# A change to a kernel

A Trainium2 kernel in raw Bass. Each change is traced through the code before it is run; then its result is given, and at the end why.

## The kernel

This version passes the check below. Parts that the changes do not touch are left out, as marked.

~~~python
import concourse.bass as bass
from concourse import mybir
from contextlib import ExitStack
FP32 = mybir.dt.float32
INT32 = mybir.dt.int32
UINT32 = mybir.dt.uint32
ALU = mybir.AluOpType
ACT = mybir.ActivationFunctionType
AX = mybir.AxisListType
P = 128
B, T, H = 64, 128, 128
G = 4
NG = B // G
GW = G * T
EPS = 1e-5
DENOM_EPS = 1e-8
ADJ_EPS = 1e-6
E1, F1 = 8, 256
C1 = F1 // P
HEADS = 8
HD = H // HEADS
HP = 32
HC = P // HP
NC = HEADS // HC
E2, F2 = 8, 512
C2 = F2 // P
E3, F3 = 32, 32
C3 = E3 * F3 // P
EC3 = E3 // C3
SPARSITY = 0.01
NEVER = -2.0 ** 100
CAPACITY = float(-(-B * T * 5 // (4 * E1)))
STEPS = 8
def pipelined(eng, n, parts):
    depth = max(lag for lag, _ in parts)
    first = depth + 2 + depth % 2
    def one(j):
        for lag, emit in parts:
            if 0 <= j - lag < n:
                emit(j - lag, (j - lag) % 2, (j - lag) // 2)
    for j in range(first):
        one(j)
    with eng.Fori(first // 2, n // 2) as half:
        for u in range(2):
            for lag, emit in parts:
# ... lines 46 to 55 stand in the diff
    in_turn(n, [(lag, lambda i, emit=emit: emit(i, i % 2, i // 2)) for lag, emit in parts])
def reused(eng, sem, i, lag, per=1):
    if isinstance(i, int) and i < lag:
        return
    eng.wait_ge(sem, (i - (lag - 1)) * per)
def program(nc, a, out):
    ctx = ExitStack()
    with ctx:
        def sb(name, shape, dt=FP32):
            return ctx.enter_context(nc.sbuf_tensor(name, shape, dt))
        layers = [ExitStack()]
        def layer():
            layers.pop().close()
            layers.append(ExitStack())
        def lb(name, shape, dt=FP32):
            return layers[0].enter_context(nc.sbuf_tensor(name, shape, dt))
        held = []
        def release():
            if held:
                nc.clear_and_free_semaphores(held)
                nc.all_engine_barrier()
                held.clear()
        def sems(phase, names):
            release()
            held.extend(nc.alloc_semaphore(name=f"{phase}_{n}") for n in names.split())
            return type("Signals", (), dict(zip(names.split(), held)))
        X = sb("X", [P, B * H])
        AT = sb("AT", [P, B * T])
        FEAT = sb("FEAT", [P, B * T])
        AUX = sb("AUX", [P, B * T + B])
        EXP = sb("EXP", [P, 6144])
        BANKS = ctx.enter_context(nc.psum_tensor("BANKS", [P, 8, 512], FP32))
        PS = [BANKS[:, k, :] for k in range(8)]
        ident = sb("ident", [P, P])
        ones = sb("ones", [P, P])
        iota8 = sb("iota8", [P, 8])
        mhalf = sb("mhalf", [P, G])
        epsilon = sb("epsilon", [P, G])
        STAGE = sb("STAGE", [P, 2, GW])
        STATS = sb("STATS", [P, 2, G, 6])
        MV = sb("MV", [P, 2, G, 2])
        RS = sb("RS", [P, 2, 5, G])
        STATSB = sb("STATSB", [P, 2, G, 6])
        MVB = sb("MVB", [P, 2, G, 2])
        RSB = sb("RSB", [P, 2, 2, G])
        WA = sb("WA", [P, 2, GW])
        WB = sb("WB", [P, 2, GW])
        WC = sb("WC", [P, 2, GW])
        WD = sb("WD", [P, 2, GW])
        WC2 = sb("WC2", [P, 2, GW])
        WF = sb("WF", [P, 2, GW])
        WE = sb("WE", [P, 2, GW])
        GATES = sb("GATES", [P, 2, B])
        POS = sb("POS", [P, 2, B], INT32)
        def cols(t, i, w=GW, at=0, n=None):
            n = w if n is None else n
            return t[:, i * w + at:i * w + at + n] if isinstance(i, int) else t[:, bass.ds(i * w + at, n)]
        def tile(t, k):
            return t[:, k * T:(k + 1) * T]
        weights = {}
        w_shapes = dict(rel=(H, H), root=(H, H), g0=(H, 1), be0=(H, 1), b0=(H, 1))
        def weight(name, shape, src, eng, sem):
            weights[name] = lb("w_" + name, shape)
            eng.dma_start(weights[name][:], src).then_inc(sem, 16)
        def column(v):
            return v.rearrange("(p a) -> p a", a=1)
        setup = type("Signals", (), {n: ctx.enter_context(nc.semaphore("setup_" + n)) for n in ("zero", "const", "load")})
        def wait_apart(eng, sem, value):
            value = value if isinstance(value, int) else eng.to_reg(value)
            eng.wait_ge(setup.const, 1)
            eng.wait_ge(sem, value)
        def statistics(v, i, par, stats, mv, s_raw, s_mv):
            for k in range(G):
                last = v.bn_stats(stats[:, par, k, :], cols(X, i, GW, k * H, H))
            last.then_inc(s_raw, 1)
            wait_apart(v, s_raw, i + 1)
            for k in range(G):
                last = v.bn_aggr(mv[:, par, k, :], stats[:, par, k, :])
            last.then_inc(s_mv, 1)
        def inverse_deviation(pool, i, par, mv, rs, s_mv, s_var, s_rstd):
# ... lines 136 to 163 left out
        s = sems("l0", "later in0 in1 adjT_ps adjT raw mv var pw rstd r2 xn x1 h_ps hT hw_ps hw conv relu back x2 "
# ... lines 165 to 176 left out
        with nc.Block() as block:
            @block.sync
            def _(sp):
# ... lines 180 to 184 left out
                unrolled(NG, [(0, load)])
# ... lines 186 to 194 left out
            def _(v):
                def stats(i, par, half):
                    wait_apart(v, (s.in0, s.in1)[par], 32 * half + 32)
                    statistics(v, i, par, STATS, MV, s.raw, s.mv)
                def norm(i, par, half):
# ... lines 200 to 217 left out
                unrolled(NG, [(0, stats), (1, norm), (3, add), (1, plain)])
            @block.gpsimd
            def _(pool):
# ... lines 221 to 238 left out
                unrolled(NG, [(0, dev), (3, dev2)])
            FEAT_v = FEAT[:].rearrange("p (t b) -> p b t", b=B)
            @block.scalar
            def _(act):
                def relu(i, par, half):
                    act.wait_ge(s.conv, i + 1)
                    reused(act, s.back, i, 2)
                    act.activation(WD[:, par], PS[3], ACT.Relu, bias=W["b0"][:]).then_inc(s.relu, 1)
                def hT(i, par, half):
                    act.wait_ge(s.h_ps, i + 1)
                    reused(act, s.conv, i, 2)
                    act.activation(WB[:, par], PS[1], ACT.Identity, scale=W["g0"][:], bias=W["be0"][:]).then_inc(s.hT, 1)
                def norm2(i, par, half):
# ... lines 252 to 257 left out
                def hw(i, par, half):
                    act.wait_ge(s.hw_ps, i + 1)
                    reused(act, s.conv, i, 2)
# ... lines 261 to 273 left out
                unrolled(NG, [(3, relu), (2, hT), (4, norm2), (2, hw), (0, adjT), (4, xT)])
            @block.tensor
            def _(pe):
# ... lines 277 to 290 left out
                def conv(i, par, half):
# ... lines 292 to 298 left out
                    last.then_inc(s.conv, 1)
# ... lines 300 to 308 left out
                unrolled(NG, [(2, hT), (3, back), (2, project), (0, adjacency), (4, xT), (2, conv)])
# ... lines 310 to 388 left out
        s = sems("l1", "sum inv h_ps x1 raw mv var rstd n1 m1 xn x_ps xT xw_ps xw root_ps root agg mix x2 raw2 mv2 var2 rstd2 n2 m2 xn2 y_ps feat")
# ... lines 390 to 403 left out
        with nc.Block() as block:
# ... lines 405 to 414 left out
            def _(pool):
# ... lines 416 to 431 left out
                unrolled(NG, [(4, dev2), (1, dev)])
            @block.vector
            def _(v):
# ... lines 435 to 462 left out
                unrolled(NG, [(4, mix), (4, add2), (1, add), (3, root)])
            @block.scalar
            def _(act):
# ... lines 466 to 469 left out
                def norm(i, par, half):
# ... lines 471 to 476 left out
                def norm2(i, par, half):
# ... lines 478 to 487 left out
                def feat(i, par, half):
                    act.wait_ge(s.y_ps, i + 1)
                    act.copy(cols(FEAT, i), PS[1]).then_inc(s.feat, 1)
                unrolled(NG, [(3, xT), (2, norm), (5, norm2), (3, xw), (5, feat)])
                act.copy(XM[:], ROWSUM)
            @block.tensor
            def _(pe):
# ... lines 495 to 514 left out
                def feat(i, par, half):
                    pe.wait_ge(s.xn2, i + 1)
                    reused(pe, s.feat, i, 1)
# ... lines 518 to 528 left out
                unrolled(NG, [(3, xT), (3, project), (3, root), (0, hidden), (5, feat), (3, aggregate)])
        s = sems("route", "br lg m nm e sm rs rw ld l1 l2 scl sc m2 nm2 e2 sm2 rs2 rw2 top idx d ed den w1 w2 idf "
# ... lines 531 to 544 left out
        with nc.Block() as block:
# ... lines 546 to 575 left out
            def _(v):
# ... lines 577 to 600 left out
                v.max(R[:, 12, :], R[:, 10, :]).then_inc(s.top, 1)
                v.wait_ge(s.top, 1)
# ... lines 603 to 648 left out
        with nc.Block() as block:
            @block.sync
            def _(sp):
# ... lines 652 to 657 left out
                in_turn(R_W1, [(0, load)])
# ... lines 659 to 673 left out
            def _(pool):
# ... lines 675 to 690 left out
                in_turn(B, [(1, biased), (3, dev), (0, beta)])
            @block.tensor
            def _(pe):
# ... lines 694 to 714 left out
                in_turn(B, [(0, up), (1, down)])
            @block.scalar
            def _(act):
# ... lines 718 to 729 left out
                in_turn(B, [(0, gelu), (1, first)])
            @block.vector
            def _(v):
# ... lines 733 to 737 left out
                def stats(i):
# ... lines 739 to 743 left out
                def norm(i):
# ... lines 745 to 753 left out
                in_turn(B, [(2, aggr), (1, mix), (3, norm), (3, residual), (1, stats)])
# ... lines 755 to 759 left out
        with nc.Block() as block:
            @block.gpsimd
            def _(pool):
# ... lines 763 to 770 left out
                unrolled(NG, [(0, dev)])
            @block.vector
            def _(v):
                def stats(i, par, half):
# ... lines 775 to 783 left out
                unrolled(NG, [(0, stats), (2, bias), (3, values)])
# ... lines 785 to 787 left out
            def _(act):
                def norm(i, par, half):
# ... lines 790 to 798 left out
                unrolled(NG, [(1, xT), (0, norm)])
            @block.tensor
            def _(pe):
# ... lines 802 to 811 left out
                def keep_warm(i, par, half):
# ... lines 813 to 815 left out
                unrolled(NG, [(2, values), (0, keep_warm), (1, xT)])
        s = sems("att", "zero half0 half1 qk_ps qk score top ex pT pTa vp pv inv ot y x1")
# ... lines 818 to 828 left out
        with nc.Block() as block:
# ... lines 830 to 896 left out
            def _(act):
# ... lines 898 to 901 left out
                def exps(i, par, half):
                    reused(act, s.pT, i, 2, 2)
                    for k in range(2):
                        act.wait_ge(s.top, 2 * i + k + 1)
# ... lines 906 to 912 left out
            def _(v):
                def tops(i, par, half):
                    reused(v, s.ex, i, 2, 2)
                    for k in range(2):
                        v.wait_ge(s.score, 2 * i + k + 1)
                        v.tensor_reduce(NEGMAX[:, par, 4 * k:4 * k + 4].rearrange("p (j c) -> p j c", j=2),
                                        BANKS[:, 2 * k:2 * k + 2, 0:NC * T].rearrange("p j (c t) -> p j c t", c=NC),
                                        AX.X, ALU.max, negate=True).then_inc(s.top, 1)
# ... lines 921 to 939 left out
        s = sems("rt2", "w blank ctab raw mv var rstd xn x_ps xT lg_ps lg top idx idf d th w2 oh m ms car rk rb pp pf pos ids "
# ... lines 941 to 951 left out
        OH = lb("OH", [P, NG, G, 2, E2])
        PFA = lb("PFA", [P, NG, G, 2])
# ... lines 954 to 1008 left out
        with nc.Block() as block:
            @block.gpsimd
            def _(pool):
# ... lines 1012 to 1035 left out
                in_turn(NG, [(0, dev), (4, send)])
                for r in range(R_SEND):
                    pool.wait_ge(s_sent[r], 2 * G * 16 * len(range(r, NG, R_SEND)))
# ... lines 1039 to 1042 left out
                in_turn(NT2, [(0, send)])
# ... lines 1044 to 1046 left out
            def _(sp):
# ... lines 1048 to 1071 left out
                for r in range(R_SEND):
                    sp.wait_ge(s_sent[r], 2 * G * 16 * len(range(r, NG, R_SEND)))
                sp.wait_ge(s.ex2_blank, E2 * 16)
                in_turn(NT2, [(0, load)])
            @block.tensor
            def _(pe):
# ... lines 1078 to 1083 left out
                def logits(i):
# ... lines 1085 to 1105 left out
                def rank(i):
# ... lines 1107 to 1116 left out
                def totals(i):
                    if i == NG - 1:
                        pe.matmul(PS[7][:, 0:E2], ones[:], CAR[:, NG % 4, 0, :], start=True, stop=True).then_inc(s.ex2_tot, 1)
                pe.wait_ge(s.w, 16)
                in_turn(NG, [(1, xT), (4, up), (1, logits), (3, rank), (3, totals), (5, down)])
# ... lines 1122 to 1150 left out
                in_turn(NT2, [(0, turn), (1, up), (2, down)])
            @block.scalar
            def _(act):
# ... lines 1154 to 1171 left out
                in_turn(NG, [(1, xT), (1, twin), (2, th), (4, gelu)])
# ... lines 1173 to 1184 left out
                in_turn(NT2, [(0, xT), (1, gelu)])
            @block.vector
            def _(v):
                def stats(i):
                    statistics(v, i, i % 2, STATS, MV, s.raw, s.mv)
                def norm(i):
# ... lines 1191 to 1201 left out
                def top(i):
# ... lines 1203 to 1208 left out
                    last.then_inc(s.top, 1)
                    wait_apart(v, s.top, i + 1)
# ... lines 1211 to 1215 left out
                def choice(i):
# ... lines 1217 to 1236 left out
                def place(i):
# ... lines 1238 to 1249 left out
                def tables(i):
                    if i < NG - 1:
# ... lines 1252 to 1287 left out
                in_turn(NG, [(0, stats), (1, norm), (4, place), (2, top), (3, choice), (6, add), (4, tables)])
# ... lines 1289 to 1297 left out
                def result(t):
# ... lines 1299 to 1305 left out
                for r in range(R_SEND):
                    v.wait_ge(s_sent[r], 2 * G * 16 * len(range(r, NG, R_SEND)))
                in_turn(NT2, [(0, first), (3, result)])
        layer()
        s = sems("l3", "w raw mv var rstd xn x_ps xT sw_ps sw conv x1 raw2 mv2 var2 rstd2 nb xn2 ids twin f_ps f lg_ps lg top "
                 "idx part hot ms car rk rb pp pf pos neg posw dw dws g1 ctab got0 got1 got2 half used blank shift1 sent0 "
# ... lines 1312 to 1354 left out
        NQ = NT3 // 4
# ... lines 1356 to 1386 left out
        with nc.Block() as block:
            @block.gpsimd
            def _(pool):
# ... lines 1390 to 1423 left out
                in_turn(NG, [(0, dev), (2, dev2), (2, clear), (6, send)])
                for r in range(R_SEND3):
                    pool.wait_ge(s_sent3[r], G * 16 * len(range(r, NG, R_SEND3)))
# ... lines 1427 to 1430 left out
                in_turn(NT3, [(0, send)])
                for k in range(RG3):
                    pool.wait_ge(s_out3[k], 4 * 16 * (NQ // RG3))
            @block.sync
            def _(sp):
# ... lines 1436 to 1462 left out
                                         a["L3_ffn_b1"].rearrange("(g e) f -> e g f", e=M3)[e:e + 1]).then_inc(load_e3, 16)
                        sp.dma_start(BT3_G[j:j + M3, :, P:2 * P], a["L3_ffn_b2"].rearrange("(g e) d -> e g d", e=M3)).then_inc(load_e3, 16)
                in_turn(NG, [(0, fetch), (2, later)])
                sp.wait_ge(s.blank, 1 + L3 * 16)
                def load(t):
                    r = sp.value_load(ROWI3[0:1, t:t + 1]).with_bounds(min_val=0, max_val=ROWS3 - P)
                    if t >= R3:
                        sp.wait_ge(s_out3[t // 4 % RG3], 4 * 16 * (t // R3))
                    sp.dma_start(XI3[:, t % R3, :], sent3[bass.ds(r, P), :]).then_inc(s_in3[t % R3], 16)
                sp.wait_ge(s.ex3_zr, 1)
                for e in range(0, L3 // 2):
                    r = sp.value_load(ZROW3[0:1, e:e + 1]).with_bounds(min_val=0, max_val=ROWS3 - P)
                    sp.dma_start(sent3[bass.ds(r, P), :], NONE3[:, e:e + ROW3]).then_inc(s.ex3_blank, 16)
                sp.wait_ge(s.ex3_tab, 2)
                for r in range(R_SEND3):
                    sp.wait_ge(s_sent3[r], G * 16 * len(range(r, NG, R_SEND3)))
                sp.wait_ge(s.ex3_blank, L3 * 16)
                in_turn(NT3, [(0, load)])
            @block.tensor
            def _(pe):
                def keep_warm(i):
                    pe.matmul(BANKS[:, 7, :].rearrange("p (g h) -> p g h", g=G), ident[:], ident[:].unsqueeze(1).to_broadcast([P, G, H]),
                              start=True, stop=True)
                def keep_warm_late(i):
                    if i < NG - 1:
                        keep_warm(i)
                def xT(i):
                    pe.wait_ge(s.xn, i + 1)
                    reused(pe, s.xT, i, 1)
                    transpose4(pe, PS[0], WA[:, i % 2], s.x_ps)
                def support(i):
                    pe.wait_ge(s.xT, i + 1)
                    reused(pe, s.sw, i, 1)
                    for k in range(G):
                        last = pe.matmul(tile(PS[1], k), tile(WB[:, i % 2], k), dw[:], start=True, stop=True)
                    last.then_inc(s.sw_ps, 1)
                def conv(i):
                    bank = PS[2 + i % 2]
                    reused(pe, s.x1, i, 2)
                    pe.matmul(bank.rearrange("p (g h) -> p g h", g=G), ones[0:1, :], b3row[:].unsqueeze(1).to_broadcast([1, G, H]),
                              start=True, stop=False, skip_group_check=True)
                    pe.wait_ge(s.sw, i + 1)
                    for k in range(G):
                        last = pe.matmul(tile(bank, k), cols(AT, i, GW, k * T, T), tile(WC2[:, i % 2], k),
                                         start=False, stop=(k == G - 1), skip_group_check=True)
                    last.then_inc(s.conv, 1)
                def feat(i):
                    pe.wait_ge(s.xn2, i + 1)
                    reused(pe, s.f, i, 1)
                    for k in range(G):
                        last = pe.transpose(tile(PS[4], k), tile(WE[:, i % 2], k), ident[:])
                    last.then_inc(s.f_ps, 1)
                def logits(i):
                    pe.wait_ge(s.f, i + 1)
                    reused(pe, s.idx, i, 1)
                    pe.matmul(PS[5][:, 0:G * E3].rearrange("p (g e) -> p g e", g=G), ones[0:1, :],
                              rbrow[:].unsqueeze(1).to_broadcast([1, G, E3]), start=True, stop=False, skip_group_check=True)
                    for k in range(G):
                        last = pe.matmul(PS[5][:, k * E3:(k + 1) * E3], tile(WF[:, i % 2], k), rw3[:],
                                         start=False, stop=(k == G - 1), skip_group_check=True)
                    last.then_inc(s.lg_ps, 1)
                def rank(i):
                    pe.wait_ge(s.hot, i + 1)
                    if i:
                        pe.wait_ge(s.car, i)
                        pe.wait_ge(s.rb, i)
                    dst = PS[6][:, 0:G * L3]
                    pe.matmul(dst, UPPER3[:], HOT[:, i % 4].rearrange("p g e -> p (g e)"), start=True, stop=False, skip_group_check=True)
                    for k in range(G - 1):
                        rest = HOT[:, i % 4, k, :].unsqueeze(1).to_broadcast([P, G - 1 - k, L3])
                        pe.matmul(PS[6][:, (k + 1) * L3:G * L3].rearrange("p (g e) -> p g e", e=L3), ones[:], rest,
                                  start=False, stop=False, skip_group_check=True)
                    before = CAR3[:, i % 4, :].unsqueeze(1).to_broadcast([P, G, L3])
                    pe.matmul(dst.rearrange("p (g e) -> p g e", e=L3), ones[:], before,
                              start=False, stop=True, skip_group_check=True).then_inc(s.rk, 1)
                pe.wait_ge(s.w, 4 * 16)
                pe.wait_ge(s.dws, 1)
                pe.wait_ge(s.ctab, 2)
                def totals(i):
                    if i == NG - 1:
# ... lines 1543 to 1549 stand in the diff
                pe.transpose(PS[5][0:1, 256:256 + NT3], ROWF3[0:NT3, :], ident[0:NT3, 0:NT3]).then_inc(s.ex3_flip, 1)
                def turn(q):
                    reused(pe, s.ex3_hot, q, 2)
                    pe.wait_ge(s.ex3_xn, q + 1)
                    pe.transpose(OB3[q % 2][:, 0:P], OP3[:, q % 2, :], ident[:])
                    reused(pe, s.ex3_xT, q, 2)
                    transpose4(pe, PS[q % 2], XN3[:, q % 2], s.ex3_t_ps)
                def mask(q):
                    pe.wait_ge(s.ex3_hot, q + 1)
                    pe.wait_ge(s.ex3_w, 8 * (q + 1))
                    reused(pe, s.ex3_hT, q, 2)
                    reused(pe, s.ex3_y, q, 2)
                    for j in range(4):
                        pe.matmul(tile(PS[2 + q % 2], j), BR3[q % 3][:, j, 0:P], OT3[:, q % 2, :],
                                  start=(j == 0), stop=False, skip_group_check=True)
                    pe.matmul(Y3[q % 2].rearrange("p (k h) -> p k h", k=4), OT3[:, q % 2, :], BR3[q % 3][:, :, P:2 * P],
                              start=True, stop=False, skip_group_check=True)
                def up(q):
                    pe.wait_ge(s.ex3_xT, q + 1)
                    for j in range(4):
                        last = pe.matmul(tile(PS[2 + q % 2], j), WR3[q % 3][:, 256 * j:256 * j + P], tile(XT3[:, q % 2], j),
                                         start=False, stop=True, skip_group_check=True)
                    last.then_inc(s.ex3_h_ps, 1)
                def down(q):
                    pe.wait_ge(s.ex3_hT, q + 1)
                    for j in range(4):
                        last = pe.matmul(tile(Y3[q % 2], j), tile(HT3[:, q % 2], j), WR3[q % 3][:, 256 * j + P:256 * j + 2 * P],
                                         start=False, stop=True, skip_group_check=True)
                    last.then_inc(s.ex3_y_ps, 1)
                in_turn(NQ, [(0, turn), (1, mask), (1, up), (2, down)])
            @block.scalar
            def _(act):
                def norm(i):
                    act.wait_ge(s.shift1, i + 1)
                    reused(act, s.x_ps, i, 2)
                    for k in range(G):
                        last = act.activation(tile(WA[:, i % 2], k), cols(X, G * i + k, H), ACT.Identity,
                                              scale=RS[:, i % 2, 1, k:k + 1], bias=NB3[:, i % 2, k:k + 1])
                    last.then_inc(s.xn, 1)
                def xT(i):
                    act.wait_ge(s.x_ps, i + 1)
                    reused(act, s.sw_ps, i, 2)
                    act.copy(WB[:, i % 2], PS[0]).then_inc(s.xT, 1)
                def support(i):
                    act.wait_ge(s.sw_ps, i + 1)
                    reused(act, s.conv, i, 2)
                    act.copy(WC2[:, i % 2], PS[1]).then_inc(s.sw, 1)
                def norm2(i):
                    slot, par = i % R_SEND3, i % 2
                    act.wait_ge(s.nb, i + 1)
                    reused(act, s.f_ps, i, 2)
                    for k in range(G):
                        last = act.activation(tile(WE[:, par], k), cols(X, G * i + k, H), ACT.Identity,
                                              scale=OUTBOX3[:, slot, k, AT_R:AT_R + 1], bias=OUTBOX3[:, slot, k, AT_R + 1:AT_R + 2])
                    last.then_inc(s.xn2, 1)
                    act.copy(OUTBOX3[:, slot, :, AT_X:AT_R], cols(X, i).rearrange("p (k h) -> p k h", k=G)).then_inc(s.twin, 1)
                def feat(i):
# ... lines 1607 to 1613 stand in the diff
                        e = act.value_load(EOFI3[0:1, 4 * q + j:4 * q + j + 1]).with_bounds(min_val=0, max_val=L3 - 1)
                        rows = slice(32 * j, 32 * j + M3)
                        act.copy(BR3[q % 3][rows, j, :], BT3[rows, bass.ds(e * 256, 256)]).then_inc(s.ex3_w, 1)
                        act.copy(WR3[q % 3][:, 256 * j:256 * j + 256], WT3[:, bass.ds(e * 256, 256)]).then_inc(s.ex3_w, 1)
                def units(q):
                    act.wait_ge(s.ex3_h_ps, q + 1)
                    reused(act, s.ex3_y_ps, q, 2)
                    act.activation(HT3[:, q % 2, :], PS[2 + q % 2], ACT.Relu).then_inc(s.ex3_hT, 1)
                act.wait_ge(s.ex3_zr, 1)
                for e in range(L3 // 2, L3):
                    r = act.value_load(ZROW3[0:1, e:e + 1]).with_bounds(min_val=0, max_val=ROWS3 - P)
                    act.dma_start(sent3[bass.ds(r, P), :], NONE3[:, e:e + ROW3]).then_inc(s.ex3_blank, 16)
                act.wait_ge(load_e3, (2 * L3 + 4 * (M3 + 1)) * 16)
                act.wait_ge(s.ex3_tab, 2)
                act.wait_ge(s.none, 5)
                in_turn(NQ, [(2, units), (0, first)])
            @block.vector
            def _(v):
                def combine(i):
                    v.wait_ge(s_got[i % 3], 2 * 16 * (i // 3 + 1))
                    for n in range(2):
                        for k in range(G):
                            b = G * i + k
                            x = cols(X, b, H)
                            last = v.scalar_tensor_tensor(x, GOT[:, i % 3, n, k * H:(k + 1) * H], GATES[:, n, b:b + 1], x,
                                                          ALU.mult, ALU.add)
                        last.then_inc((s.half, s.used)[n], 1)
                        v.wait_ge((s.half, s.used)[n], i + 1)
                def stats(i):
                    statistics(v, i, i % 2, STATS, MV, s.raw, s.mv)
                def shift1(i):
                    v.wait_ge(s.rstd, i + 1)
                    reused(v, s.xn, i, 2)
                    v.scalar_tensor_tensor(NB3[:, i % 2, :], MV[:, i % 2, :, 0], -1.0, RS[:, i % 2, 1, :], ALU.mult, ALU.mult
                                           ).then_inc(s.shift1, 1)
                def add(i):
                    v.wait_ge(s.conv, i + 1)
                    v.scalar_tensor_tensor(cols(X, i), PS[2 + i % 2], 0.0, cols(X, i), ALU.max, ALU.add).then_inc(s.x1, 1)
                    wait_apart(v, s.x1, i + 1)
                    statistics(v, i, i % 2, STATSB, MVB, s.raw2, s.mv2)
                def shift(i):
                    slot, par = i % R_SEND3, i % 2
                    v.wait_ge(s.rstd2, i + 1)
                    if i >= R_SEND3:
                        v.wait_ge(s_sent3[slot], G * 16 * (i // R_SEND3))
                    v.tensor_copy(OUTBOX3_I[:, slot, :, AT_R + 2], IDS3[:, G * i:G * i + G]).then_inc(s.ids, 1)
                    v.tensor_copy(OUTBOX3[:, slot, :, AT_R], RSB[:, par, 1, :])
                    v.scalar_tensor_tensor(OUTBOX3[:, slot, :, AT_R + 1], MVB[:, par, :, 0], -1.0, RSB[:, par, 1, :], ALU.mult, ALU.mult
                                           ).then_inc(s.nb, 1)
                def top(i):
                    par = i % 2
                    v.wait_ge(s.lg_ps, i + 1)
                    for k in range(G):
                        last = v.max(TOP3[:, par, k, :], PS[5][:, k * E3:(k + 1) * E3])
                    last.then_inc(s.top, 1)
                    wait_apart(v, s.top, i + 1)
                    for k in range(G):
                        last = v.max_index(IDX3[:, par, k, :], TOP3[:, par, k, :], PS[5][:, k * E3:(k + 1) * E3])
                    last.then_inc(s.idx, 1)
                def choice(i):
                    par, ring = i % 2, i % 4
                    v.wait_ge(s.idx, i + 1)
                    v.tensor_scalar(PART3[:, par, 0, :], IDX3[:].bitcast(INT32)[:, par, :, 0], 2, None, ALU.arith_shift_right)
                    v.tensor_scalar(PART3[:, par, 1, :], IDX3[:].bitcast(INT32)[:, par, :, 0], M3 - 1, None, ALU.bitwise_and
                                    ).then_inc(s.part, 1)
                    reused(v, s.rk, i, 3)
                    v.wait_ge(s.part, i + 1)
                    v.tensor_tensor(HOT[:, ring], iota32[:, 0:L3].unsqueeze(1).to_broadcast([P, G, L3]),
                                    PART3[:, par, 0, :].unsqueeze(2).to_broadcast([P, G, L3]), ALU.is_equal).then_inc(s.hot, 1)
                    v.tensor_tensor(OUTBOX3[:, i % R_SEND3, :, 0:M3], iota32[:, 0:M3].unsqueeze(1).to_broadcast([P, G, M3]),
                                    PART3[:, par, 1, :].unsqueeze(2).to_broadcast([P, G, M3]), ALU.is_equal)
                    v.wait_ge(s.hot, i + 1)
                    v.reduce_sum(MS3[:], HOT[:, ring].rearrange("p g e -> p e g"), AX.X).then_inc(s.ms, 1)
                    v.wait_ge(s.ms, i + 1)
                    v.tensor_tensor(CAR3[:, (i + 1) % 4, :], CAR3[:, ring, :], MS3[:], ALU.add).then_inc(s.car, 1)
                def place(i):
                    v.wait_ge(s.rk, i + 1)
                    v.tensor_tensor(RB3[:].rearrange("p g e -> p (g e)"), PS[6][:, 0:G * L3],
                                    EBASE3[:].rearrange("p g e -> p (g e)"), ALU.add).then_inc(s.rb, 1)
                    v.wait_ge(s.rb, i + 1)
                    v.tensor_tensor(PP3[:], HOT[:, i % 4], RB3[:], ALU.mult).then_inc(s.pp, 1)
                    v.wait_ge(s.pp, i + 1)
                    v.reduce_sum(PF3[:, i % 2, :], PP3[:], AX.X).then_inc(s.pf, 1)
                    v.wait_ge(s.pf, i + 1)
                    v.tensor_copy(POS3[:, G * i:G * i + G], PF3[:, i % 2, :]).then_inc(s.pos, 1)
                v.wait_ge(s.w, 4 * 16)
                v.tensor_scalar(dw[:], w3[:], SPARSITY, None, ALU.is_gt).then_inc(s.posw, 1)
                v.tensor_scalar(dwn[:], w3[:], -SPARSITY, None, ALU.is_lt).then_inc(s.neg, 1)
                v.wait_ge(s.neg, 1)
                v.wait_ge(s.posw, 1)
                v.tensor_tensor(w3[:], dw[:], dwn[:], ALU.subtract).then_inc(s.dw, 1)
                v.wait_ge(s.dw, 1)
                v.tensor_scalar(dw[:], w3[:], SPARSITY, None, ALU.mult).then_inc(s.dws, 1)
                v.wait_ge(s.g1, 1)
                v.wait_ge(s.ctab, 3)
                def ends(i):
# ... lines 1710 to 1716 stand in the diff
                v.wait_ge(s.ex3_bi, 1)
                v.tensor_copy(NTF3[:], BI3[:]).then_inc(s.ex3_nt, 1)
                v.wait_ge(s.ex3_nt, 1)
                v.wait_ge(s.ex3_tri, 1)
                v.tensor_tensor(CUP3[:], TRI3[:], NTF3[:].unsqueeze(1).to_broadcast([P, L3, L3]), ALU.mult).then_inc(s.ex3_cu, 1)
                v.wait_ge(s.ex3_cu, 1)
                v.reduce_sum(CUM3[:], CUP3[:], AX.X).then_inc(s.ex3_cu, 1)
                v.wait_ge(s.ex3_cu, 2)
                v.tensor_scalar(LE3, CUM3[:], PIDX3[:, 0:1], None, ALU.is_le).then_inc(s.ex3_ge, 1)
                v.scalar_tensor_tensor(PRP3, CUM3[:], PIDX3[:, 0:1], NTF3[:], ALU.is_le, ALU.mult).then_inc(s.ex3_prp, 1)
                v.wait_ge(s.ex3_ge, 1)
                v.reduce_sum(TOE3, LE3, AX.X).then_inc(s.ex3_sel, 1)
                v.wait_ge(s.ex3_prp, 1)
                v.reduce_sum(PREV3, PRP3, AX.X).then_inc(s.ex3_prv, 1)
                v.wait_ge(s.ex3_sel, 1)
                v.tensor_scalar(EOF3, TOE3, float(L3 - 1), None, ALU.min).then_inc(s.ex3_ex, 1)
                v.wait_ge(s.ex3_prv, 1)
                v.tensor_tensor(DD3, PIDX3[:], PREV3, ALU.subtract).then_inc(s.ex3_dd, 1)
                v.wait_ge(s.ex3_dd, 1)
                v.tensor_scalar(DD3, DD3, float(P), None, ALU.mult).then_inc(s.ex3_dd, 1)
                v.wait_ge(s.ex3_dd, 2)
                v.scalar_tensor_tensor(ROWF3, TOE3, float(CAP3), DD3, ALU.mult, ALU.add).then_inc(s.ex3_row, 1)
                v.wait_ge(s.ex3_flip, 1)
                v.tensor_copy(ROWI3[:], PS[5][0:1, 256:256 + NT3]).then_inc(s.ex3_tab, 1)
                v.tensor_copy(EOFI3[:], PS[5][0:1, 128:128 + NT3]).then_inc(s.ex3_tab, 1)
                def norm(q):
                    reused(v, s.ex3_t_ps, q, 2)
                    for j in range(4):
                        t = 4 * q + j
                        v.wait_ge(s_in3[t % R3], 16 * (t // R3 + 1))
                        v.tensor_scalar(tile(XN3[:, q % 2], j), XI3[:, t % R3, AT_X:AT_R], XI3[:, t % R3, AT_R:AT_R + 1],
                                               XI3[:, t % R3, AT_R + 1:AT_R + 2], ALU.mult, ALU.add)
                    at = 4 * q % R3
                    v.tensor_copy(OP3[:, q % 2, :].rearrange("p (k c) -> p k c", k=4)[:, :, 0:M3], XI3[:, at:at + 4, 0:M3]).then_inc(s.ex3_xn, 1)
                def xT(q):
                    v.wait_ge(s.ex3_t_ps, q + 1)
                    reused(v, s.ex3_h_ps, q, 2)
                    v.tensor_copy(OT3[:, q % 2, :], OB3[q % 2][:, 0:P]).then_inc(s.ex3_hot, 1)
                    v.tensor_copy(XT3[:, q % 2, :], PS[q % 2]).then_inc(s.ex3_xT, 1)
                def result(q):
                    v.wait_ge(s.ex3_y_ps, q + 1)
                    if q >= RG3:
                        v.wait_ge(s_out3[q % RG3], 4 * 16 * (q // RG3))
                    at = (4 * q) % R3
# ... lines 1761 to 1767 stand in the diff
    import numpy as np
    import concourse.bacc as bacc
    from concourse.bass_utils import run_bass_kernel_spmd
    nc = bacc.Bacc("TRN2", target_bir_lowering=False, num_devices=1)
    arrays, aps = {}, {}
    for name, value in inputs.items():
        v = np.ascontiguousarray(value)
        arrays["in_" + name] = v
        aps[name] = nc.dram_tensor("in_" + name, v.shape, mybir.dt.from_np(v.dtype), kind="ExternalInput").ap()
    for name in ("Wq", "Wk", "Wv", "Wo"):
        wt = np.ascontiguousarray(np.asarray(inputs["L2_gnn_" + name]).T)
        arrays[f"in_L2_gnn_{name}_T"] = wt
        aps[f"L2_gnn_{name}_T"] = nc.dram_tensor(f"in_L2_gnn_{name}_T", wt.shape, FP32, kind="ExternalInput").ap()
    for name, shape in (("L2_ffn_b1s", (C2, P)), ("L3_ffn_router_w", (E3, H))):
        wt = np.ascontiguousarray(np.asarray(inputs[name]).reshape(shape).T)
        arrays[f"in_{name}_T"] = wt
        aps[f"{name}_T"] = nc.dram_tensor(f"in_{name}_T", wt.shape, FP32, kind="ExternalInput").ap()
    out = nc.dram_tensor("out_x", (B, T, H), FP32, kind="ExternalOutput").ap()
    program(nc, aps, out)
    return run_bass_kernel_spmd(nc, [arrays], core_ids=[0]).results[0]["out_x"]
~~~

## The check

Each version is built for the chip and then run in the instruction-level simulator with its race detector on. The run must end, and the outputs must be finite and agree with the reference within bounds. A version can fail by a data race, a semaphore race, a deadlock, NaN or inf, wrong values, a read of memory that it has not written, or a refusal by the build. The simulator fills memory that was never written with NaN and refuses most reads of bytes that still belong to an earlier tile.

## Change 1, to the kernel above

~~~diff
--- before.py
+++ after.py
@@ -46,10 +46,10 @@
                 emit(2 * half + (u - lag), (u - lag) % 2, half + (u - lag) // 2)
     for j in range(n, n + depth):
         one(j)
-def in_turn(n, parts):
+def in_turn(n, parts, last=None):
     depth = max(lag for lag, _ in parts)
     for j in range(n + depth):
-        for lag, emit in parts:
+        for lag, emit in last if last and j >= n else parts:
             if 0 <= j - lag < n:
                 emit(j - lag)
 def unrolled(n, parts):
@@ -1543,7 +1543,8 @@
                         pe.wait_ge(s.car, NG)
                         pe.matmul(PS[7][:, 0:L3], ones[:], CAR3[:, NG % 4, :], start=True, stop=True).then_inc(s.ex3_tot, 1)
                 in_turn(NG, [(2, conv), (0, keep_warm), (4, logits), (1, xT), (0, keep_warm), (3, feat), (1, support), (6, keep_warm_late),
-                             (5, totals), (5, rank), (0, keep_warm)])
+                             (5, totals), (5, rank), (0, keep_warm)],
+                        [(6, keep_warm_late), (4, logits), (5, totals), (5, rank), (1, xT), (1, support), (2, conv), (3, feat)])
                 pe.wait_ge(s.ex3_ex, 1)
                 pe.transpose(PS[5][0:1, 128:128 + NT3], EOF3[0:NT3, :], ident[0:NT3, 0:NT3])
                 pe.wait_ge(s.ex3_row, 1)
@@ -1607,7 +1608,8 @@
                     act.wait_ge(s.f_ps, i + 1)
                     reused(act, s.lg_ps, i, 2)
                     act.copy(WF[:, i % 2], PS[4]).then_inc(s.f, 1)
-                in_turn(NG, [(1, norm), (1, xT), (3, norm2), (3, feat), (1, support)])
+                in_turn(NG, [(1, norm), (1, xT), (3, norm2), (3, feat), (1, support)],
+                        [(1, norm), (3, norm2), (1, xT), (1, support), (3, feat)])
                 def first(q):
                     reused(act, s.ex3_y_ps, q, 3)
                     for j in range(4):
@@ -1710,7 +1712,8 @@
                     if i == NG - 1:
                         v.wait_ge(s.ex3_tot, 1)
                         v.tensor_tensor(ZROW3[:], PS[7][:, 0:L3], EBASE3[:, 0, :], ALU.add).then_inc(s.ex3_zr, 1)
-                in_turn(NG, [(1, shift1), (0, combine), (0, stats), (5, choice), (3, shift), (2, add), (4, top), (6, ends), (6, place)])
+                in_turn(NG, [(1, shift1), (0, combine), (0, stats), (5, choice), (3, shift), (2, add), (4, top), (6, ends), (6, place)],
+                        [(1, shift1), (6, ends), (6, place), (5, choice), (3, shift), (4, top), (2, add)])
                 v.tensor_scalar(AI3[:], PS[7][:, 0:L3], float(P - 1), None, ALU.add).then_inc(s.ex3_ai, 1)
                 v.wait_ge(s.ex3_ai, 1)
                 v.tensor_scalar(BI3[:], AI3[:], 7, None, ALU.arith_shift_right).then_inc(s.ex3_bi, 1)
@@ -1761,7 +1764,7 @@
                     made = Y3[q % 2].rearrange("p (k h) -> p k h", k=4)
                     v.scalar_tensor_tensor(YO3[:, at:at + 4, :], made, 0.0, XI3[:, at:at + 4, AT_X:AT_R], ALU.max, ALU.add).then_inc(s.ex3_y, 1)
                 v.wait_ge(s.none, 5)
-                in_turn(NQ, [(4, result), (2, xT), (0, norm)])
+                in_turn(NQ, [(5, result), (2, xT), (0, norm)])
         release()
         layer()
 def kernel(**inputs):
~~~

### Trace

1. The hunks, in order.
 - `in_turn` gains `last`; with it set, trips `j >= n` iterate `last` instead of `parts`. `depth` still comes from `parts`.
 - PE, layer 3: a drain list for `conv, logits, xT, feat, support, keep_warm_late, totals, rank` (banks 0 to 7).
 - ACT: a drain list for `norm, norm2, xT, support, feat` (WA, WB, WC2, WE, WF, OUTBOX3).
 - DVE: a drain list for `shift1, ends, place, choice, shift, top, add` (NB3, HOT, CAR3, RB3, IDX3, OUTBOX3, banks 2, 3, 5, 6, 7).
 - DVE, expert loop: `result` moves from lag 4 to lag 5 (YO3, XI3, Y3, `ex3_y`, `s_out3`).

2. Completeness. NG = 64 // 4 = 16. On PE, depth is 6, so the drain is j = 16..21. Lag-0 parts have `j - lag >= 16` there and would emit nothing, so leaving out the three `keep_warm` entries, `combine` and `stats` drops no call. Every other name keeps its lag: PE 6,4,5,5,1,1,2,3; ACT 1,3,1,1,3; DVE 1,6,6,5,3,4,2. Each index is therefore still emitted exactly once, and increment totals stay at 16 per semaphore. Other callers pass no `last`, and `last and j >= n` falls back to `parts`. Nothing is lost.

3. Trip j = 16, DVE. Order: shift1(15), place(10), choice(11), shift(13), top(12), add(14). shift1(15) waits rstd >= 16 and xn >= 14. place(10) waits rk >= 11, from PE rank(10) at j = 15. choice(11) waits idx >= 12 (top(11), j = 15) and rk >= 9. shift(13) waits rstd2 >= 14, fed by add(13) at j = 15. top(12) waits lg_ps >= 13. add(14) waits conv >= 15.

4. Trip j = 16, PE. logits(12) waits f >= 13 and idx >= 12, both from j = 15. rank(11) waits hot >= 12 (choice(11)), car >= 11 and rb >= 11 (place(10)). xT(15) waits xn >= 16 and xT >= 15. support(15) waits xT >= 16 and sw >= 15. conv(14) waits x1 >= 13 and sw >= 15. feat(13) waits xn2 >= 14 and f >= 13.

5. Trip j = 16, ACT. norm(15) waits shift1 >= 16; norm2(13) waits nb >= 14 and f_ps >= 12; xT(15) waits x_ps >= 16; support(15) waits sw_ps >= 16 and conv >= 14; feat(13) waits f_ps >= 14. Is there a ring? PE support(15) depends on ACT xT(15), behind norm2(13), behind DVE shift(13). shift(13) stands before top(12) and add(14), and needs neither conv(14) nor feat(13). conv(14) then frees add(14), the last DVE item. The graph is acyclic.

6. Pool keeps its order: at j = 16 dev2(14), clear(14), send(10). dev2(14) presumably follows mv2 from add(14), now the last item on DVE. Can an earlier DVE item need send(10)? Only shift(13), through `s_sent3[slot]`, which names send(13 - R_SEND3). R_SEND3 is in left-out lines. In the old order, shift(i) at trip i+3 preceded place(i-3) in that same trip, so R_SEND3 = 3 would have locked already. With 4 or more, shift(13) needs send(9) or earlier, from pool trip 15. The bodies of `send` and `clear` are left out.

7. Later trips. At j = 17, place(11) needs rk >= 12 (rank(11)), choice(12) idx >= 13, shift(14) rstd2 >= 15 after add(14), top(13) logits(13), and add(15) conv(15). PE rank(12) needs hot >= 13 and rb >= 12, both early on DVE; conv(15) comes after. At j = 18, shift(15) follows add(15). At j = 20, PE emits keep_warm_late(14), totals(15) (car >= 16), rank(15) (rb >= 15); DVE emits place(14), choice(15). At j = 21, ends(15) waits ex3_tot and place(15) waits rk >= 16. All are met.

8. Bank 7: could a warm-up matmul overwrite the totals? keep_warm_late(14) precedes totals(15) at j = 20, and keep_warm_late(15) is suppressed by `if i < NG - 1`. The Trainium skill's TensorE page has matmuls complete in program order, so ends(15) reads totals.

9. Swapping place before choice. place(i-1) reads `HOT[:, (i-1) % 4]`, choice(i) writes `HOT[:, i % 4]`: slots 2 and 3 for i = 11. choice(11) writes CAR3 slot 0, last read by rank(8), covered by rk >= 9. Bank 6: rank(i) waits rb >= i, after place(i-1) read it. choice(i) reads the CAR3 slot that choice(i-1) wrote without waiting on car; ScalarE and VectorE queues are strict FIFO per the skill's PSUM page, but its VectorE page warns that same-engine read-after-write needs a semaphore. Here the wait on ms >= i+1, raised by a later instruction than the earlier CAR3 write, stands directly before the read. That closes it, in the new order too.

10. Double buffers. TOP3/IDX3: top(i+2) is at trip i+6, choice(i) at i+5. MVB/RSB: shift(i) at trip i+3, add(i+2) at i+4; dev2(i+2) comes later. WE: norm2 waits f_ps >= i-1. WF: feat waits lg_ps >= i-1. Bank 5: logits waits idx >= i. Banks 2 and 3: conv waits x1 >= i-1. None leaned on the old within-trip order.

11. Lag 5 for result. Before result(q), DVE now issues also xT(q+2) and norm(q+4). xT(q+2) needs turn(q+2) and h_ps >= q+1; norm(q+4) needs t_ps >= q+3, again turn(q+2). PE reaches turn(q+2) after mask(q), which needs ex3_y >= q-1, i.e. result(q-2): issued. result(q) needs down(q), behind mask(q+1), which needs result(q-1): issued. Middle case q = 8: mask(9) needs y >= 8, result(7). No ring through PE or ACT (`units` and `first` wait only on PE).

12. The XI3 ring. norm(q+4) needs `load`, which waits `s_out3[t // 4 % RG3]` for quad q+4-RG3. That must be q-1 or less, so RG3 >= 5; the old lag needed 4. RG3 is in left-out lines. `4 * 16 * (NQ // RG3)` as each slot's final count points to RG3 dividing NQ. With shift 2 and M3 - 1, M3 = 4 and L3 = 8; 64 token tiles plus 8 group remainders suggest NT3 = 72 and NQ = 18, whose divisors of at least 4 start at 6. With 6, norm(q+4) needs result(q-2), issued. The size is inferred, not printed.

13. Data for the later result: Y3[q % 2] is rewritten by mask(q+2) only after ex3_y >= q+1; XI3 slots are reloaded only after output. The last trips j = 18..22 emit results 13..17, so no quad is dropped.

14. Weighing. The drain reorders keep every wait satisfiable and every buffer guarded. The riskiest item is result at lag 5 against the XI3 ring; the `s_out3` wait in `load` guards the data, and the probable RG3 of 6 leaves a quad of slack. A hang remains only if RG3 were 4. The forecast is a pass.

Verdict before the run: it passes the check (chance of passing: 86 in 100).

### Result

The version passed the check.

## Why change 1 passed

A near version failed with a data race:

~~~text
PsumBankConflict: PSUM bank conflict (core 0): DVE READ(BANKS) and the earlier PE WRITE(BANKS) both use PSUM bank 7, partitions 0-31, and nothing orders them: the earlier instruction is PE instruction #6922 and engine DVE is only synchronized with PE instructions through #6916.
Prior Instruction I-35547 :  PE Matmult out=[dt.float32@BANKS_set+3584:[[4096, 128], [1, 512]]] in=[dt.float32@ident_set:[[128, 128], [0, 4], [1, 128]], dt.float32@ident_set:[[128, 128], [1, 128]]] start_tensor_calc=True stop_tensor_calc=True tile_size=(128, 128) tile_position=(0, 0) 
[cut]
~~~

From that version to this one:

~~~diff
--- before.py
+++ after.py
@@ -1545,5 +1545,5 @@
                 in_turn(NG, [(2, conv), (0, keep_warm), (4, logits), (1, xT), (0, keep_warm), (3, feat), (1, support), (6, keep_warm_late),
                              (5, totals), (5, rank), (0, keep_warm)],
-                        [(4, logits), (5, totals), (5, rank), (1, xT), (1, support), (2, conv), (3, feat), (6, keep_warm_late)])
+                        [(6, keep_warm_late), (4, logits), (5, totals), (5, rank), (1, xT), (1, support), (2, conv), (3, feat)])
                 pe.wait_ge(s.ex3_ex, 1)
                 pe.transpose(PS[5][0:1, 128:128 + NT3], EOF3[0:NT3, :], ident[0:NT3, 0:NT3])
~~~

The place most easily broken is PSUM bank 7 at the end of layer 3. `keep_warm_late` writes all of it, `totals(15)` writes `PS[7][:, 0:L3]` and raises `ex3_tot`, and `ends(15)` reads it after `v.wait_ge(s.ex3_tot, 1)`. In the drain trip j = 20, PE emits `keep_warm_late(14)`, `totals(15)` and `rank(15)`; at j = 21 `if i < NG - 1` suppresses `keep_warm_late(15)`. This version puts the warm-up first, so no later warm-up write follows the totals.

The near version put it last: totals, five rank matmuls (1 + 3 + 1), then the warm-up, which `ex3_tot` does not cover. The message fits: DVE is synchronized through #6916, likely the totals matmul, and the conflicting write is #6922, six later, with `ident` as both inputs. The two versions differ only in the place of `keep_warm_late` in that list. The printed part of the message names no DVE instruction; the reader is likely `ends(15)`, which waits for `ex3_tot`, because the later `AI3` read stands behind `place(15)` and its wait for `rk >= 16`, raised after #6916.

The rule comes from the message (nothing orders the DVE read and the PE write in one bank) and from the Trainium skill's PSUM page on bank collisions. Such a write could also replace the totals. The remaining reorders keep their waits, and the later `result` needs an XI3 ring deeper than four quads, which the pass bears out.

On a chip. No chip run of this version is shown, and a pass in the simulator leaves that open.

The trace in hindsight. The forecast was right. Step 8 decided it: it put `keep_warm_late(14)` before `totals(15)` at j = 20 and found the j = 21 call suppressed, which is exactly the order the near version lacked. One detail of step 2 is false: `ex3_tot` and `ex3_zr` are raised once each, not 16 times; its conclusion that no increment is lost holds. Step 6 rested on the left-out R_SEND3 and the left-out pool bodies. Step 12 inferred RG3, NT3 = 72 and NQ = 18, and step 13's trips 18 to 22 rest on that NQ. The pass settles that neither ring locks in the simulator; it does not print their sizes. Step 14 ranked the XI3 ring as the riskiest item, while the near version's run shows bank 7 to be the place where a small difference in this edit failed.

To carry over. When a change reorders the drain trips of a software pipeline, check for each shared PSUM bank and quadrant that no dummy or warm-up matmul is issued into it after the matmul whose increment releases the reader, unless a wait or a barrier first orders PE after the reader, and run the last trips by index to see which guarded calls still emit.
